# A change to a kernel

A Trainium2 kernel in raw Bass. Each change is traced through the code before it is run; then its result is given, and at the end why.

## The inputs

From the reference program:

~~~python
kernel_name = 'mk_prb_d2_jaxref_r8_60b62a'
~~~

The reference program's inputs, by name, type and shape:

~~~text
L0_attn_hidden_states: float32 [8, 512, 128]
L0_attn_wq: float32 [128, 128]
L0_attn_bq: float32 [128]
L0_attn_wk: float32 [128, 128]
L0_attn_bk: float32 [128]
L0_attn_wv: float32 [128, 128]
L0_attn_bv: float32 [128]
L0_attn_wo: float32 [128, 128]
L0_attn_bo: float32 [128]
L0_ffn_w_router: float32 [128, 8]
L0_ffn_w1: float32 [8, 128, 512]
L0_ffn_b1: float32 [8, 512]
L0_ffn_w2: float32 [8, 512, 128]
L0_ffn_b2: float32 [8, 128]
L1_attn_g1: float32 [128]
L1_attn_Wq: float32 [1024, 128]
L1_attn_Wkv: float32 [128, 128]
L1_attn_Wout: float32 [128, 1024]
L1_attn_g2: float32 [128]
L1_ffn_w_gate: int32 [384, 128]
L1_ffn_w_up: int32 [384, 128]
L1_ffn_w_down: int32 [128, 384]
~~~

## The kernel

This version passes the check below. Parts that the changes do not touch are left out, as marked.

~~~python
from contextlib import ExitStack
import concourse.bass as bass
from concourse import mybir
ALU = mybir.AluOpType
ACT = mybir.ActivationFunctionType
AX = mybir.AxisListType
F32 = mybir.dt.float32
F32R = mybir.dt.float32r
BF16 = mybir.dt.bfloat16
I32 = mybir.dt.int32
U32 = mybir.dt.uint32
P = 128
B = 8
T = 512
E = 128
NT = T // P
# ... lines 17 to 20 left out
HG = 4
G = H0 // HG
# ... lines 23 to 25 left out
BAND = [(0, 384, 0, 128), (0, 512, 0, 0), (0, 512, 1, 0), (128, 384, 1, 0)]
BAND_T = [(0, 384, 0), (0, 512, 384), (0, 512, 896), (128, 384, 1408)]
# ... lines 28 to 30 left out
FC = F0 // P
TT = B * NT
TURN_B = 4
TURNS_B = -(-(TT + NE - 1) // TURN_B)
NS = TURNS_B * TURN_B
# ... lines 36 to 39 left out
H1, D1 = 16, 64
NP = H1 // 2
QB, PB = 3, 4
QSCALE1, NORM_EPS, ROOT_SCALE = 16.0, 1e-12, 4.0
HID = 384
HC = HID // P
DEQUANT = 1.0 / 127.0
DR, AR = 3, 2
PER_N = dict(n_full=11, n_free=11, own=6, var=1, veps=1, rstd=1, xn=1, xcopied=1, halved=8, parted=8,
             k_dma0=16 * HG, k_dma1=16 * HG, k_dma2=16 * HG, k_dma3=16 * HG, lg=1, lge=1, gate=1)
PER_L = dict(d_full=17, d_free=17, own=1, mcol=1)
# ... lines 51 to 61 stand in the diff
N_SORT = 9
class Signal:
    def __init__(self, ctx, nc, phase, name, per):
        self.name = f"{phase}_{name}"
        self.sem = ctx.enter_context(nc.semaphore(self.name))
        self.most = 0
        self.per, self.credit, self.n = per, CREDITED.get(name, 0), 0
    def add(self, k):
        self.n += k
        self.most = max(self.most, self.n)
        return k
    def restart(self):
        self.n = 0
    def at(self, b, k):
        return b * self.per + (k + self.credit)
class Ring:
    def __init__(self, full, free, slots):
        self.full, self.free, self.slots = full, free, slots
        self.number = {}
    def fillable(self, b, what):
        n = self.number.setdefault(what, len(self.number))
        return self.free.at(b, max(n - len(self.slots) + 1, 0))
    def slot(self, what):
        return self.slots[self.number[what] % len(self.slots)]
    def filled(self, b, what):
        return self.full.at(b, self.number[what] + 1)
    def before(self, b, what):
        return self.free.at(b, self.number[what])
    def emptied(self, b, what, before=0):
        return self.free.at(b, max(self.number[what] + 1 - before, 0))
def two_layers(nc, x, wq, bq, wk, bk, wv, bv, wo, bo, w_router, w1, b1, w2, b2,
# ... lines 93 to 95 left out
    with ExitStack() as ctx:
# ... lines 97 to 100 left out
        banks_d = [ctx.enter_context(nc.psum_tensor(f"ring_d{n}", [P, T], F32)) for n in range(DR)]
        gather = ctx.enter_context(nc.psum_tensor("gather", [P, T], F32))
# ... lines 103 to 108 left out
        wq_rep, wk_rep = sb("wq_rep", [P, G, HG, 4, D0]), sb("wk_rep", [P, G, HG, 4, D0])
# ... lines 110 to 118 left out
        ident = sb("ident", [P, P])
# ... lines 120 to 131 left out
        xn, xn_t = sb("xn", [P, NT, E]), sb("xn_t", [P, T])
        stats, mv = sb("stats", [P, NT, 6]), sb("mv", [P, NT, 2])
        veps, rstd = sb("veps", [P, NT]), sb("rstd", [P, NT])
        exponents = sb("exponents", [P, NT + H1])
        full, hi = sb("full", [P, T]), sb("hi", [P, T], F32R)
        k_rows, q_rows = sb("k_rows", [P, G, T], F32R), sb("q_rows", [P, G, T], F32R)
        q_max = sb("q_max", [P, 2, T], F32R)
        rows = sb("rows", [P, H0, T], F32R)
# ... lines 140 to 143 left out
        arena = sb("arena", [P, 16384])
        o_raw, o_t = sb("o_raw", [P, T]), sb("o_t", [P, T])
        rden = sb("rden", [P, NT, HG])
        o_n, acc = sb("o_n", [P, NT, E]), sb("acc", [P, NT, E])
# ... lines 148 to 150 left out
        ksum, klen = sb("ksum", [P, NT]), sb("klen", [P, NT])
        k_stack = k_rows[:, 0:2, :]
        q_sum, q_len, q_rn = sb("q_sum", [P, H1]), sb("q_len", [P, H1]), sb("q_rn", [P, H1])
        probs = arena[:, 0:8 * 2 * HALF0].rearrange("p (h n) -> p h n", h=8)
# ... lines 155 to 162 left out
        x_t = arena[:, b_at + 1536:b_at + 1792].rearrange("p (u t) -> p u t", u=2)
        y_out = arena[:, b_at + 1792:b_at + 2304].rearrange("p (u e) -> p u e", u=TURN_B)
        tile_expert = arena[:, b_at + 2304:b_at + 2304 + NS + 2].bitcast(I32)
        assert b_at + 2304 + NS + 2 <= 16384
        at_place = rows[:, 0:TT * P // T, :].rearrange("p h (a c) -> p (h a) c", c=P)
        spare = rows[:, TT * P // T:, :].rearrange("p h t -> p (h t)")
        parts = spare[:, 0:2 * TT * NS].rearrange("p (t a s) -> p t a s", t=TT, a=2)
        tile_steps, tile_rows = parts[:, :, 0, :], parts[:, :, 1, :]
# ... lines 171 to 183 stand in the diff
        spare = v_aug[:].rearrange("p j h d -> p (j h d)")
        spread_made = spare[:, 0:NP * P].rearrange("p (n d) -> p n d", n=NP)
        v1 = spare[:, 0:NT * D1].rearrange("p (j d) -> p j d", j=NT)
        h1 = spare[:, 256:1792].rearrange("p (c t) -> p c t", c=HC)
        fin = o_t[:].rearrange("p (i e) -> p i e", i=NT)
        rsum = m_cols[:].rearrange("p i h r -> p (i h r)")
        rsum_rows = q_max[:, 0, :]
# ... lines 191 to 196 left out
        ones, before, steps = sort_view(P), sort_view(P), sort_view(TT)
# ... lines 198 to 236 left out
        SB, SR, SC = signals("B", PER_B), signals("R", PER_R), signals("C", PER_C)
        def credit(eng, *names):
            for n in names:
                eng.sem_inc(n.sem, n.credit)
        def phase_end(eng, n):
            eng.drain().then_inc(s_phase, 1)
# ... lines 243 to 248 stand in the diff
        @block.tensor
        def _(pe):
            pe.wait_ge(s_pool, N_POOL)
            def mm(out, lhs, rhs, start=True, stop=True):
                return pe.matmul(out, lhs, rhs, start=start, stop=stop, skip_group_check=True)
            def turn(slot, tile_of, n=NT):
                return [pe.transpose(slot[:, i * P:(i + 1) * P], tile_of(i), ident[:]) for i in range(n)][-1]
            pe.wait_ge(s_set, N_SETUP)
            credit(pe, SA["pv"])
            def turn_x0(b):
                N = SN["N"]
                SN["n_full"].restart()
                pe.wait_ge(SN["xn"].sem, SN["xn"].at(b, 1))
                pe.wait_ge(N.free.sem, N.fillable(b, "xn.T"))
                turn(N.slot("xn.T"), lambda i: xn[:, i, :]).then_inc(N.full.sem, N.full.add(1))
            def project(b, which, g, w):
                N = SN["N"]
# ... lines 266 to 268 left out
            def project_v(b):
                N = SN["N"]
# ... lines 271 to 273 left out
            def route(b):
                N = SN["N"]
# ... lines 276 to 278 left out
            def score_rows(s, t, b, g, i, heads):
                D = s["D"]
                if i == 0 and heads[0] == 0:
                    pe.wait_ge(SN["parted"].sem, SN["parted"].at(b, 2 * g + 2))
                    pe.wait_ge(SN["k_dma"][g].sem, SN["k_dma"][g].at(b, 16 * HG))
                first, many, _, _ = BAND[i]
# ... lines 285 to 291 left out
                pe.wait_ge(D.free.sem, D.fillable(t, ("q_max", g)))
                turn(D.slot(("q_max", g)), lambda i: m_cols[:, i].rearrange("p h r -> p (h r)")).then_inc(D.full.sem, D.full.add(1))
            def attend(b, last):
                s = SA
                D, A = s["D"], s["A"]
                for name in ("d_full", "a_full", "pv"):
                    s[name].restart()
                def score_cols(g, h, half):
                    pe.wait_ge(A.free.sem, A.fillable(b, ("probs", HG * g + h, half)))
                    sl = A.slot(("probs", HG * g + h, half))
                    for j in (2 * half, 2 * half + 1):
                        first, many, at = BAND_T[j]
                        at += 128 if half == 0 else -HALF0
                        ins = mm(sl[:, at:at + many], rows[:, HG * g + h, j * P:(j + 1) * P],
                                 q_max[:, g % 2, first:first + many])
                    ins.then_inc(A.full.sem, A.full.add(1))
                def values(g, js):
                    if js[0] == PV_ORDER[0]:
                        pe.wait_ge(s["masked"].sem, s["masked"].at(b, 2 * HG * (g + 1)))
                        pe.wait_ge(s["g_free"].sem, s["g_free"].at(b, g))
                        pe.wait_ge(SN["n_free"].sem, SN["N"].emptied(b, "v"))
                    for j in js:
                        first, many, at = BAND_T[j]
# ... lines 315 to 319 left out
                        ins.then_inc(s["pv"].sem, s["pv"].add(1))
                def turn_out(g):
                    pe.wait_ge(s["g_free"].sem, s["g_free"].at(b, g + 1))
# ... lines 323 to 328 left out
                        pe.wait_ge(s["q_max"].sem, s["q_max"].at(b, g))
# ... lines 330 to 337 left out
                                pe.wait_ge(s["q_max"].sem, s["q_max"].at(b, g))
# ... lines 339 to 357 left out
                        pe.wait_ge(D.free.sem, D.before(b, ("q_max", 0)))
# ... lines 359 to 405 left out
            def up(b, u):
                pe.wait_ge(s["xt_free"].sem, s["xt_free"].at(b, u + 1))
                pe.wait_ge(s["staged"].sem, s["staged"].at(b, u - 1))
                for c in range(FC):
                    ins = mm(hidden_bank(u, c), staged[:, u, 0:F0].rearrange("p (f c) -> p c f", c=FC)[:, c], x_t[:, u % 2])
                    if (c + 1) % (FC // 2) == 0:
                        ins.then_inc(s["h_full"].sem, s["h_full"].add(1))
            def down(b, u):
                pe.wait_ge(s["h_free"].sem, s["h_free"].at(b, u + 1))
                pe.wait_ge(s["y_free"].sem, s["y_free"].at(b, max(u - 1, 0)))
                for c in range(FC):
                    ins = mm(y_bank(u), hidden[:, u % 2, c],
# ... lines 418 to 442 left out
            def turn_x(b, behind=True):
                s = SR
                R = s["R"]
                if behind:
                    pe.wait_ge(SC["a_free"].sem, SC["A"].emptied(b - 1, ("probs", NP - 1, 2)))
# ... lines 448 to 451 left out
            def project_kv(b):
                R = SR["R"]
                pe.wait_ge(R.free.sem, R.emptied(b, "xa.T"))
                pe.wait_ge(R.free.sem, R.fillable(b, "k|v"))
                sl = R.slot("k|v")
# ... lines 457 to 461 left out
            def first_q(b):
                R = SR["R"]
                for n in range(2):
                    pe.wait_ge(R.free.sem, R.fillable(b, ("q", n)))
                    q_of(n, R.slot(("q", n))).then_inc(R.full.sem, R.full.add(1))
            def turn_k(b):
# ... lines 468 to 477 stand in the diff
                for name in ("d_full", "a_full", "pv"):
                    s[name].restart()
                if not last:
                    SR["r_full"].restart()
                def project_q(n):
                    pe.wait_ge(D.free.sem, D.fillable(b, ("q", n)))
                    q_of(n, D.slot(("q", n))).then_inc(D.full.sem, D.full.add(1))
                def gate_up(c):
                    pe.wait_ge(A.free.sem, A.fillable(b, ("gu", c)))
                    sl = A.slot(("gu", c))
                    [mm(sl[:, n * T:(n + 1) * T], wffn[:, n, c * P:(c + 1) * P], xn_t[:])
# ... lines 489 to 519 stand in the diff
                    pe.wait_ge(D.free.sem, D.fillable(b, ("o", n)))
                    sl = D.slot(("o", n))
                    [mm(sl[D1 * c:D1 * c + D1, j * P:T], v1[:, j, :], p_of(n, c, j), start=(j == 0), stop=(j == NT - 1))
                     for j in range(NT) for c in range(2)][-1].then_inc(D.full.sem, D.full.add(1))
                def sums1(m):
                    if m == 0:
                        pe.wait_ge(s["g_free"].sem, s["g_free"].at(b, 0))
                    for j in range(NT):
                        for h in range(HG):
# ... lines 529 to 544 stand in the diff
                        values1(n - 1)
                        if n % 2 == 0:
                            sums1(n // 2 - 1)
                values1(NP - 1)
                if not last:
                    turn_x(b + 1)
                sums1(NP // 2 - 1)
                pe.wait_ge(s["h1"].sem, s["h1"].at(b, HC))
                pe.wait_ge(D.free.sem, D.fillable(b, "ffn"))
                sl = D.slot("ffn")
# ... lines 555 to 563 left out
                pe.wait_ge(s["g_free"].sem, s["g_free"].at(b, 1))
                pe.wait_ge(s["inverted"].sem, s["inverted"].at(b, 1))
                spread_sums(0)
                spread_sums(1)
                for n in range(NP):
                    if n + 2 < NP:
                        spread_sums(n + 2)
                    pe.wait_ge(D.free.sem, D.emptied(b, ("1/sum", n)))
                    ins = [mm(gather[:, i * P:(i + 1) * P], o1[:, n, i * P:(i + 1) * P], wout1_sb[:, n, :],
                              start=(n == 0 and i == 0), stop=(n == NP - 1)) for i in range(NT)][-1]
                    if n == NP - 1:
# ... lines 575 to 584 stand in the diff
            attend(B - 1, last=True)
        @block.sync
        def _(sp):
            def first(dst, src):
                sp.dma_start(dst, src, allow_slow_non_contiguous=True).then_inc(s_first, 16)
                n_first[0] += 1
            def later(dst, src):
                sp.dma_start(dst, src, allow_slow_non_contiguous=True).then_inc(s_later, 16)
# ... lines 593 to 608 left out
                sp.wait_ge(s["parted"].sem, s["parted"].at(b, 2 * g + 1))
# ... lines 610 to 654 left out
                sp.wait_ge(s["fin"].sem, s["fin"].at(b, 1))
                sp.dma_start(out_d[bass.ds(b, 1)].rearrange("o p i e -> (o p) i e"), fin).then_inc(s["stored"].sem, s["stored"].add(16))
            sp.wait_ge(s["stored"].sem, 16 * B + 1)
        @block.gpsimd
        def _(pool):
# ... lines 660 to 684 left out
                pool.wait_ge(s["var"].sem, s["var"].at(b, k))
                apart(pool)
                pool.tensor_scalar(veps[:], mv[:, :, 1], EPS, None, ALU.add).then_inc(s["veps"].sem, s["veps"].add(1))
                pool.wait_ge(s["veps"].sem, s["veps"].at(b, k))
                pool.tensor_tensor(rstd[:], veps[:], exponents[:, 0:NT], ALU.pow).then_inc(s["rstd"].sem, s["rstd"].add(1))
# ... lines 690 to 696 left out
                pool.wait_ge(s["xn"].sem, s["xn"].at(b, 1))
                pool.tensor_copy(xn_all[:, bass.ds(b * NT, NT), :], xn[:]).then_inc(s["xcopied"].sem, s["xcopied"].add(1))
# ... lines 699 to 703 left out
                        pool.wait_ge(s["A"].free.sem, s["A"].emptied(b, ("probs", h, half)))
# ... lines 705 to 710 left out
                            pattern=[[0, 2], [-1 if half == 0 else 1, P]], channel_multiplier=1 if half == 0 else -1).then_inc(s["masked"].sem, s["masked"].add(1))
# ... lines 712 to 764 left out
                pool.tensor_copy(tokens_now[:], turn).then_inc(SB["turn"].sem, SB["turn"].add(1))
# ... lines 766 to 771 left out
            pool.wait_ge(SB["turn"].sem, SB["turn"].at(0, 1))
# ... lines 773 to 781 left out
                    pool.wait_ge(SB["turn"].sem, SB["turn"].at(b, 1))
# ... lines 783 to 794 left out
                pool.wait_ge(s["added"].sem, s["added"].at(b, 0))
# ... lines 796 to 805 left out
                pool.wait_ge(s["sums"].sem, s["sums"].at(b, k))
                pool.tensor_tensor(q_len[:, 0:2 * NT], q_sum[:, 0:2 * NT], exponents[:, NT:3 * NT],
                                   ALU.pow).then_inc(s["lens"].sem, s["lens"].add(1))
            def k_length(b):
                s = SR
                pool.wait_ge(s["sums"].sem, s["sums"].at(b, 1))
                pool.tensor_tensor(klen[:], ksum[:], exponents[:, NT:2 * NT], ALU.pow).then_inc(s["lens"].sem, s["lens"].add(1))
            def attend(b, last):
                s = SC
                for name in ("veps", "rstd", "lens", "masked"):
                    s[name].restart()
                for name in () if last else ("veps", "rstd", "lens"):
                    SR[name].restart()
                for n in range(NP):
# ... lines 820 to 826 stand in the diff
                            v = arena[:, at + lo:at + lo + 2 * gap].rearrange("p (j t) -> p j t", j=2)[:, :, 0:P]
                            ins = pool.affine_select(out=v, in_=v, compare_op=ALU.is_ge, fill=0.0, base=0,
                                                     pattern=[[0, 2], [1, P]], channel_multiplier=-1)
                        ins.then_inc(s["masked"].sem, s["masked"].add(1))
# ... lines 831 to 852 left out
        def _(act):
# ... lines 854 to 862 left out
            def x_turned0(b):
                N = SN["N"]
# ... lines 865 to 867 left out
            def halve(b, which, g, col, scale):
                s = SN
                N = s["N"]
                act.wait_ge(N.full.sem, N.filled(b, (which, g)))
                act.wait_ge(s["parted"].sem, s["parted"].at(b, 2 * g + (which == "q")))
                sl = N.slot((which, g))
# ... lines 874 to 882 left out
            def attend(b, last):
                s = SA
                A = s["A"]
# ... lines 886 to 888 left out
                    act.wait_ge(s["pv"].sem, s["pv"].at(b, g + 1))
                    if g:
                        act.wait_ge(s["D"].full.sem, s["D"].filled(b, ("o.T", g - 1)))
                    act.activation(o_raw[:], gather[:], ACT.Copy).then_inc(s["g_free"].sem, s["g_free"].add(1))
                for g in range(G):
                    ahead = g + 2 < G or not last
                    b_ahead = b + (g + 2) // G
                    for i in range(HG):
                        h = HG * g + i
                        for half in range(2):
                            act.wait_ge(A.full.sem, A.filled(b, ("probs", h, half)))
                            sl = A.slot(("probs", h, half))
                            if half == 0:
                                act.wait_ge(s["pv"].sem, s["pv"].at(b, max(g - 1, 0)))
# ... lines 903 to 930 left out
            with act.Fori(0, TURNS_B) as b:
                for u in range(TURN_B):
                    act.wait_ge(s["y_full"].sem, s["y_full"].at(b, max(u - 2 + 1, 0)))
                    for c in range(FC):
                        if c % (FC // 2) == 0:
                            act.wait_ge(s["h_full"].sem, s["h_full"].at(b, 2 * u + c // (FC // 2) + 1))
                        ins = act.activation(hidden[:, u % 2, c], hidden_bank(u, c), ACT.Relu,
# ... lines 938 to 941 left out
            def move_x(b):
                s = SR
                s["moved"].restart()
                act.wait_ge(s["r_full"].sem, s["R"].filled(b, "xn.T"))
                act.activation(xn_t[:], s["R"].slot("xn.T"), ACT.Copy).then_inc(s["moved"].sem, s["moved"].add(1))
            def move_kv(b):
                s = SR
                act.wait_ge(s["r_full"].sem, s["R"].filled(b, "k|v"))
                kv = tiles(s["R"].slot("k|v"))
                act.activation(v1, kv[:, :, D1:2 * D1], ACT.Copy)
                act.activation(kf, kv[:, :, 0:D1], ACT.Copy)
# ... lines 953 to 961 stand in the diff
                for n in range(2):
                    act.wait_ge(s["r_full"].sem, s["R"].filled(b, ("q", n)))
                    if n:
                        act.wait_ge(s["sums"].sem, s["sums"].at(b, 2))
                    act.activation(q_sq.rearrange("p g d -> p (g d)"), s["R"].slot(("q", n)),
                                   ACT.Square).then_inc(s["squared"].sem, s["squared"].add(1))
            def attend(b, last):
                s = SC
                D, A = s["D"], s["A"]
                s["a_free"].restart()
                s["squared"].restart()
                def squares(n):
                    act.wait_ge(D.full.sem, D.filled(b, ("q", n)))
                    if n == 2:
                        act.wait_ge(SR["sums"].sem, SR["sums"].at(b, 3))
                    else:
                        act.wait_ge(s["sums"].sem, s["sums"].at(b, n - 2))
                    act.activation(q_sq.rearrange("p g d -> p (g d)"), D.slot(("q", n))[:],
                                   ACT.Square).then_inc(s["squared"].sem, s["squared"].add(1))
                def gate_up(c):
                    act.wait_ge(A.full.sem, A.filled(b, ("gu", c)))
                    sl = A.slot(("gu", c))
                    act.wait_ge(s["h1"].sem, s["h1"].at(b, max(c - 1, 0)))
                    act.activation(gu[:, c % 2, 0, :], sl[:, 0:T], ACT.Tanh, scale=0.5)
# ... lines 986 to 1008 stand in the diff
                    move_x(b + 1)
# ... lines 1010 to 1019 stand in the diff
        @block.vector
        def _(dve):
            def setup(ins):
                ins.then_inc(s_set, 1)
# ... lines 1024 to 1028 left out
            def row_stats(s, src, b):
                for i in range(NT):
                    ins = dve.bn_stats(stats[:, i, :], src(i))
                ins.then_inc(s["own"].sem, s["own"].add(1))
                dve.wait_ge(s["own"].sem, s["own"].at(b, s["own"].n))
                apart(dve)
                for i in range(NT):
                    ins = dve.bn_aggr(mv[:, i, :], stats[:, i, :])
                ins.then_inc(s["var"].sem, s["var"].add(1))
            def row_apply(s, k, src, dst, b):
                dve.wait_ge(s["rstd"].sem, s["rstd"].at(b, k))
                dve.wait_ge(s["var"].sem, s["var"].at(b, k))
                for i in range(NT):
                    ins = dve.tensor_scalar(dst[:, i, :], src(i), mv[:, i, 0:1], rstd[:, i:i + 1], ALU.subtract, ALU.mult)
# ... lines 1043 to 1054 left out
                dve.wait_ge(s["xcopied"].sem, s["xcopied"].at(b, 0))
                row_apply(s, 1, lambda i: x_of(b)[:, i, :], xn, b).then_inc(s["xn"].sem, s["xn"].add(1))
# ... lines 1057 to 1060 left out
                                         in1=full[:], op0=ALU.mult, op1=ALU.add).then_inc(s["parted"].sem, s["parted"].add(1))
            def v_out(b):
                N = SN["N"]
# ... lines 1064 to 1067 left out
            def gate(b):
                s = SN
                N = s["N"]
                dve.wait_ge(N.full.sem, N.filled(b, "logits"))
                lv = N.slot("logits")[:, 0:NT * NE].rearrange("p (i e) -> p i e", i=NT)
                dve.reduce_max(lmx[:], lv, AX.X).then_inc(s["own"].sem, s["own"].add(1))
                dve.wait_ge(s["own"].sem, s["own"].at(b, s["own"].n))
                ins = dve.tensor_tensor(lg[:], lv, lmx[:].unsqueeze(2).to_broadcast([P, NT, NE]), ALU.subtract)
                ins.then_inc(N.free.sem, 1)
                dve.wait_ge(N.free.sem, N.emptied(b, "logits"))
                dve.scalar_tensor_tensor(out=lg2[:], in0=lg[:], scalar=0.0, in1=rev_e[:], op0=ALU.is_ge, op1=ALU.mult).then_inc(s["own"].sem, s["own"].add(1))
                dve.wait_ge(s["own"].sem, s["own"].at(b, s["own"].n))
                dve.reduce_max(cmx[:], lg2[:], AX.X).then_inc(s["lg"].sem, s["lg"].add(1))
                dve.wait_ge(s["lg"].sem, s["lg"].at(b, 1))
                dve.tensor_tensor(hot[:], lg2[:], cmx[:].unsqueeze(2).to_broadcast([P, NT, NE]), ALU.is_equal).then_inc(s["own"].sem, s["own"].add(1))
                dve.wait_ge(s["own"].sem, s["own"].at(b, s["own"].n))
                dve.wait_ge(s["lge"].sem, s["lge"].at(b, 1))
                dve.reduce_sum(lsum[:], lge[:], AX.X).then_inc(s["own"].sem, s["own"].add(1))
                dve.wait_ge(s["own"].sem, s["own"].at(b, s["own"].n))
# ... lines 1087 to 1115 left out
            def attend(b, last):
                s = SA
                D, A = s["D"], s["A"]
# ... lines 1119 to 1315 left out
            x_copied(0, 0)
            x_copied(0, 1)
            with dve.Fori(0, TURNS_B - 1) as b:
# ... lines 1319 to 1325 stand in the diff
                dve.wait_ge(s["own"].sem, s["own"].at(b, s["own"].n))
                dve.reciprocal(dst, length).then_inc(s["own"].sem, s["own"].add(1))
                dve.wait_ge(s["own"].sem, s["own"].at(b, s["own"].n))
            def add_experts(b):
                s = SR
                dve.wait_ge(s["back"].sem, s["back"].at(b, 16 * NT))
                dve.tensor_tensor(y_back, y_back, wgt_all[:, bass.ds(b * NT, NT)].unsqueeze(2).to_broadcast([P, NT, E]),
# ... lines 1333 to 1336 left out
            def x_turned(b):
                R = SR["R"]
# ... lines 1339 to 1341 left out
                dve.tensor_scalar(xa_t[:], R.slot("xa.T"), g1_col[:, 0:1], None, ALU.mult).then_inc(R.free.sem, R.free.add(1))
            def kv_out(b):
                s = SR
                R = s["R"]
                dve.wait_ge(s["moved"].sem, s["moved"].at(b, 2))
                dve.sem_inc(R.free.sem, R.free.add(1))
                dve.reduce_sum(ksum[:], kn, AX.X).then_inc(s["sums"].sem, s["sums"].add(1))
# ... lines 1349 to 1390 stand in the diff
                    if c:
                        dve.wait_ge(s["h1"].sem, s["h1"].at(b, c))
                    dve.scalar_tensor_tensor(out=full[:], in0=gu[:, c % 2, 0, :], scalar=1.0, in1=gu[:, c % 2, 1, :], op0=ALU.add,
                                             op1=ALU.mult).then_inc(s["own"].sem, s["own"].add(1))
                    dve.wait_ge(s["own"].sem, s["own"].at(b, s["own"].n))
                    dve.scalar_tensor_tensor(out=h1[:, c, :], in0=full[:], scalar=0.5, in1=gu[:, c % 2, 2, :],
                                             op0=ALU.mult, op1=ALU.mult).then_inc(s["h1"].sem, s["h1"].add(1))
                def values_out(n):
                    dve.wait_ge(D.full.sem, D.filled(b, ("o", n)))
                    dve.tensor_copy(o1[:, n, :], D.slot(("o", n))[:]).then_inc(D.free.sem, D.free.add(1))
# ... lines 1401 to 1406 stand in the diff
                    if n:
                        values_out(n - 1)
                    if not last and n == 3:
# ... lines 1410 to 1441 left out
                        k_unit(b + 1)
                if not last:
                    q_unit(SR, 1, b + 1)
# ... lines 1445 to 1450 stand in the diff
                dve.wait_ge(s["own"].sem, s["own"].at(b, s["own"].n))
                dve.wait_ge(s["stored"].sem, s["stored"].at(b, 0))
                dve.tensor_tensor(fin, y1, acc[:], ALU.add).then_inc(s["fin"].sem, s["fin"].add(1))
                dve.wait_ge(s["fin"].sem, s["fin"].at(b, 1))
            add_experts(0)
            row_stats(SR, lambda i: x_of(0)[:, i, :], 0)
            row_apply(SR, 1, lambda i: x_of(0)[:, i, :], xn, 0).then_inc(SR["xn"].sem, SR["xn"].add(1))
            dve.wait_ge(SR["xn"].sem, SR["xn"].at(0, 1))
            row_stats(SR, lambda i: xn[:, i, :], 0)
            row_apply(SR, 2, lambda i: xn[:, i, :], xa, 0).then_inc(SR["xa"].sem, SR["xa"].add(1))
            x_turned(0)
            kv_out(0)
            q_sums(SR, 1, 0)
            q_unit(SR, 0, 0)
            q_sums(SR, 2, 0)
# ... lines 1466 to 1471 stand in the diff
        counts = {v.name: (v.most, v.per) for s in (SN, SL, SA, SB, SR, SC) for v in s.values() if isinstance(v, Signal)}
        assert all(n == per for n, per in counts.values()), {k: v for k, v in counts.items() if v[0] != v[1]}
        assert (n_pool[0], n_set[0], n_first[0], n_later[0]) == (N_POOL, N_SETUP_ALL, N_FIRST, N_LATER), \
# ... lines 1475 to 1503 left out
~~~

## The check

Each version is built for the chip and then run in the instruction-level simulator with its race detector on. The run must end, and the outputs must be finite and agree with the reference within bounds. A version can fail by a data race, a semaphore race, a deadlock, NaN or inf, wrong values, a read of memory that it has not written, or a refusal by the build. The simulator fills memory that was never written with NaN and refuses most reads of bytes that still belong to an earlier tile.

## Change 1, to the kernel above

~~~diff
--- before.py
+++ after.py
@@ -51,11 +51,11 @@
 PER_A = dict(d_full=74, d_free=74, a_full=32, a_free=32, own=9, mcol=G, q_max=G, masked=32, pv=G, g_free=G)
 PER_B = dict(xt_full=4, xt_free=4, staged=4, h_full=4 * 2, h_free=4, y_full=4, y_free=4,
              turn=1, in0=16, in1=16, in2=16, in3=16, out0=16, out1=16, out2=16, out3=16)
-PER_R = dict(r_full=7, r_free=7, own=13, var=2, veps=2, rstd=2, xn=1, xa=1, squared=2, sums=3, lens=3, q_n=2, k_n=1, moved=4,
+PER_R = dict(r_full=7, r_free=7, own=9, var=2, veps=2, rstd=2, xn=1, xa=1, squared=2, sums=3, lens=3, k_n=1, moved=4,
              picked=1, back=16 * NT, added=1)
-PER_C = dict(squared=6, d_full=24, d_free=23, a_full=35, a_free=35, own=24, var=1, veps=1, rstd=1,
-             sums=6, lens=6, q_n=6, h1=3, masked=24, pv=4, g_free=2, inverted=1, fin=1, stored=16)
-CREDITED = dict(d_free=1, a_free=1, g_free=1, sums=1, h1=1, r_free=1, added=1, n_free=1, parted=1, q_max=1, xcopied=1, stored=1, pv=1,
+PER_C = dict(squared=6, d_full=24, d_free=23, a_full=34, a_free=34, own=18, var=1, veps=1, rstd=1,
+             sums=6, lens=6, q_lo=8, h1=3, masked=24, pv=4, g_free=2, inverted=1, fin=1, stored=16)
+CREDITED = dict(q_lo=1, d_free=1, a_free=1, g_free=1, sums=1, h1=1, r_free=1, added=1, n_free=1, parted=1, q_max=1, xcopied=1, stored=1, pv=1,
                 xt_free=1, y_full=1, y_free=1, staged=2, out0=1, out1=1, out2=1, out3=1)
 N_POOL, N_SETUP, N_SETUP_ALL, N_FIRST, N_LATER = 23, 17, 19, 29, 10
 N_LATE = 38
@@ -171,13 +171,13 @@
         probs1 = arena[:, 0:10240].rearrange("p (n t) -> p n t", n=PB)
         o1 = arena[:, 10240:14336].rearrange("p (n t) -> p n t", n=NP)
         q_sq = arena[:, 14336:14848].rearrange("p (g d) -> p g d", d=D1)
-        q_n = arena[:, 14848:15360].rearrange("p (g d) -> p g d", d=D1)
+        q_full = arena[:, 14848:15360]
+        q_nat = [t.rearrange("p (g d) -> p g d", d=D1) for t in
+                 (wk_rep[:].rearrange("p g h c d -> p (g h c d)"), o_n[:].rearrange("p i e -> p (i e)"))]
+        k_nat = wq_rep[:].rearrange("p g h c d -> p (g h c d)").rearrange("p (i r d) -> p i r d", i=NT, r=2)
+        q_hi, q_lo = rows[:, 0:QB, :], rows[:, QB:2 * QB, :]
         kf, kn = (arena[:, at:at + 256].rearrange("p (i d) -> p i d", i=NT) for at in (15360, 15616))
         y_back = arena[:, 15872:16384].rearrange("p (i e) -> p i e", i=NT)
-        spare = rows[:, 2 * QB:2 * QB + 4, :].rearrange("p h t -> p (h t)")
-        q_nat = spare.rearrange("p (n g a d) -> p n g a d", n=2, a=2, d=D1)
-        spare = rows[:, 2 * QB + 4:2 * QB + 6, :].rearrange("p h t -> p (h t)")
-        k_nat = spare.rearrange("p (a i r d) -> p a i r d", a=2, i=NT, r=2)
         spare = xn_all[:].rearrange("p t e -> p (t e)")
         gu = spare[:, 0:3072].rearrange("p (n a t) -> p n a t", n=2, a=3)
         y1, xa = (spare[:, at:at + 512].rearrange("p (i e) -> p i e", i=NT) for at in (3072, 3584))
@@ -243,6 +243,8 @@
             eng.wait_ge(s_phase, 5 * n)
         def apart(eng):
             eng.sem_inc(s_apart[0 if eng is nc.vector else 1], 1)
+        def of_half(c):
+            return slice(D1 * c, D1 * c + D1)
         def tiles(slot):
             return slot[:, :].rearrange("p (i e) -> p i e", i=NT)
         block = ctx.enter_context(nc.Block())
@@ -468,10 +470,15 @@
                 s = SR
                 R = s["R"]
                 pe.wait_ge(s["k_n"].sem, s["k_n"].at(b, 1))
-                for a in range(2):
-                    pe.wait_ge(R.free.sem, R.fillable(b, ("k.T", a)))
-                    turn(R.slot(("k.T", a)),
-                         lambda i: k_nat[:, a, i].rearrange("p r d -> p (r d)").bitcast(F32)).then_inc(R.full.sem, R.full.add(1))
+                pe.wait_ge(R.free.sem, R.fillable(b, "k.T"))
+                turn(R.slot("k.T"), lambda i: k_nat[:, i].rearrange("p r d -> p (r d)")).then_inc(R.full.sem, R.full.add(1))
+            def two_heads(n, i):
+                return q_nat[n % 2][:, 2 * i:2 * i + 2, :].rearrange("p g d -> p (g d)")
+            def turn_first_q(b):
+                R = SR["R"]
+                pe.wait_ge(R.free.sem, R.emptied(b, ("q", 0)))
+                pe.wait_ge(R.free.sem, R.fillable(b, "q.T"))
+                turn(R.slot("q.T"), lambda i: two_heads(0, i)).then_inc(R.full.sem, R.full.add(1))
             def attend(b, last):
                 s = SC
                 D, A = s["D"], s["A"]
@@ -489,31 +496,31 @@
                      for n in range(2)][-1].then_inc(A.full.sem, A.full.add(1))
                 def turn_q(n):
                     if n < 2:
-                        pe.wait_ge(SR["q_n"].sem, SR["q_n"].at(b, n + 1))
+                        pe.wait_ge(SR["r_free"].sem, SR["R"].emptied(b, ("q", n)))
                     else:
-                        pe.wait_ge(s["q_n"].sem, s["q_n"].at(b, n - 1))
+                        pe.wait_ge(D.free.sem, D.emptied(b, ("q", n)))
                     pe.wait_ge(A.free.sem, A.fillable(b, ("q.T", n)))
-                    sl = A.slot(("q.T", n))
-                    [pe.transpose(sl[:, c * T + i * P:c * T + (i + 1) * P],
-                                  q_nat[:, n % 2, 2 * i + c].rearrange("p a d -> p (a d)").bitcast(F32), ident[:])
-                     for c in range(2) for i in range(NT)][-1].then_inc(A.full.sem, A.full.add(1))
-                def stacked(out, j, q):
-                    mm(out, k_stack[:, 0, j * P:(j + 1) * P], q, stop=False)
-                    return mm(out, k_stack[:, 1, j * P:(j + 1) * P], q, start=False)
+                    turn(A.slot(("q.T", n)), lambda i: two_heads(n, i)).then_inc(A.full.sem, A.full.add(1))
+                def side_by_side(outs, j, n, first):
+                    for last, (k_part, q_part) in enumerate(((0, q_hi), (0, q_lo), (1, q_hi))):
+                        ins = [mm(outs[c], k_stack[of_half(c), k_part, j * P:(j + 1) * P], q_part[of_half(c), n % QB, first:T],
+                                  start=(last == 0), stop=(last == 2)) for c in range(2)]
+                    return ins
                 def scores(n):
-                    at = 2 * (n % QB)
-                    pe.wait_ge(A.free.sem, A.emptied(b, ("q.T", n)))
+                    pe.wait_ge(s["q_lo"].sem, s["q_lo"].at(b, n + 1))
                     for c in range(2):
                         pe.wait_ge(A.free.sem, A.fillable(b, ("probs", n, c)))
-                        sl = A.slot(("probs", n, c))
-                        stacked(sl[:, 0:512], 0, rows[:, at + c, :])
-                        stacked(sl[:, 512:896], 1, rows[:, at + c, 128:512]).then_inc(A.full.sem, A.full.add(1))
+                    sl = [A.slot(("probs", n, c)) for c in range(2)]
+                    side_by_side([sl[c][:, 0:512] for c in range(2)], 0, n, 0)
+                    for ins in side_by_side([sl[c][:, 512:896] for c in range(2)], 1, n, 128):
+                        ins.then_inc(A.full.sem, A.full.add(1))
+                def late_scores(n):
                     pe.wait_ge(A.free.sem, A.fillable(b, ("probs", n, 2)))
                     sl = A.slot(("probs", n, 2))
-                    stacked(sl[:, 0:512], 2, rows[:, at:at + 2, 256:512])
-                    stacked(sl[:, 512:768], 3, rows[:, at:at + 2, 384:512]).then_inc(A.full.sem, A.full.add(1))
+                    side_by_side([sl[:, c * T:c * T + 256] for c in range(2)], 2, n, 256)
+                    side_by_side([sl[:, c * T + 256:c * T + 384] for c in range(2)], 3, n, 384)[-1].then_inc(A.full.sem, A.full.add(1))
                 def p_of(n, c, j):
-                    at = ((c * 896, 512), (c * 896 + 512, 384), (1792 + c * 256, 256), (2304 + c * 128, 128))[j]
+                    at = ((c * 896, 512), (c * 896 + 512, 384), (1792 + c * 384, 256), (2048 + c * 384, 128))[j]
                     return probs1[:, n % PB, at[0]:at[0] + at[1]]
                 def values1(n):
                     pe.wait_ge(s["masked"].sem, s["masked"].at(b, 3 * (n + 1)))
@@ -529,16 +536,17 @@
                             ins = mm(gather[32 * h:32 * h + 32, j * P:T], pick_sum[:, m, :], p_of(2 * m + h // 2, h % 2, j),
                                      start=(m == 0 and j == 0), stop=(m == NP // 2 - 1 and j == NT - 1))
                     ins.then_inc(s["pv"].sem, s["pv"].add(1))
-                pe.wait_ge(SR["moved"].sem, SR["moved"].at(b, 4))
-                pe.wait_ge(SR["r_free"].sem, SR["R"].emptied(b, ("k.T", 1)))
-                turn_q(0)
+                pe.wait_ge(SR["moved"].sem, SR["moved"].at(b, 3))
+                pe.wait_ge(SR["r_free"].sem, SR["R"].emptied(b, "k.T"))
                 gate_up(0)
+                pe.wait_ge(SR["r_free"].sem, SR["R"].emptied(b, "q.T"))
                 for n in range(NP):
+                    scores(n)
                     if n + 2 < NP:
                         project_q(n + 2)
+                    late_scores(n)
                     if n + 1 < NP:
                         turn_q(n + 1)
-                    scores(n)
                     if n < 2:
                         gate_up(n + 1)
                     if n:
@@ -575,10 +583,12 @@
                         ins.then_inc(D.full.sem, D.full.add(1))
                     if n == NP - 2 and not last:
                         turn_k(b + 1)
+                        turn_first_q(b + 1)
             turn_x(0, behind=False)
             project_kv(0)
             first_q(0)
             turn_k(0)
+            turn_first_q(0)
             pe.wait_ge(s_late, N_LATE)
             with pe.Fori(0, B - 1) as b:
                 attend(b, last=False)
@@ -820,7 +830,7 @@
                     if n + 2 < NP:
                         q_length(s, n + 1, b)
                     at = (n % PB) * 2560
-                    for third, spans in enumerate((((0, 512),), ((896, 512),), ((1792, 256), (2304, 128)))):
+                    for third, spans in enumerate((((0, 512),), ((896, 512),), ((1792, 256), (2176, 256)))):
                         pool.wait_ge(s["A"].free.sem, s["A"].emptied(b, ("probs", n, third)))
                         apart(pool)
                         for lo, gap in spans:
@@ -953,9 +963,14 @@
                 act.activation(kn, kv[:, :, 0:D1], ACT.Square).then_inc(s["moved"].sem, s["moved"].add(1))
             def move_k(b):
                 s = SR
-                for a in range(2):
-                    act.wait_ge(s["r_full"].sem, s["R"].filled(b, ("k.T", a)))
-                    act.activation(k_stack[:, a, :], s["R"].slot(("k.T", a)), ACT.Copy).then_inc(s["moved"].sem, s["moved"].add(1))
+                act.wait_ge(s["r_full"].sem, s["R"].filled(b, "k.T"))
+                act.activation(k_stack[:, 0, :], s["R"].slot("k.T"), ACT.Copy).then_inc(s["moved"].sem, s["moved"].add(1))
+            def move_first_q(b):
+                s = SR
+                act.wait_ge(s["r_full"].sem, s["R"].filled(b, "q.T"))
+                act.wait_ge(SC["q_lo"].sem, SC["q_lo"].at(b, 0))
+                act.activation(q_full, s["R"].slot("q.T"), ACT.Copy)
+                act.activation(q_hi[:, 0, :], s["R"].slot("q.T"), ACT.Copy).then_inc(s["moved"].sem, s["moved"].add(1))
             def first_squares(b):
                 s = SR
                 s["squared"].restart()
@@ -986,23 +1001,31 @@
                     act.activation(gu[:, c % 2, 1:3, :], sl[:].rearrange("p (a t) -> p a t", a=2),
                                    ACT.Copy).then_inc(A.free.sem, A.free.add(1))
                 def q_turned(n):
-                    at = 2 * (n % QB)
                     act.wait_ge(A.full.sem, A.filled(b, ("q.T", n)))
-                    act.activation(rows[:, at:at + 2, :], A.slot(("q.T", n))[:].rearrange("p (h t) -> p h t", h=2),
-                                   ACT.Copy).then_inc(A.free.sem, A.free.add(1))
-                q_turned(0)
+                    act.wait_ge(s["q_lo"].sem, s["q_lo"].at(b, n))
+                    sl = A.slot(("q.T", n))[:, 0:T]
+                    act.activation(q_full, sl, ACT.Copy)
+                    act.activation(q_hi[:, n % QB, :], sl, ACT.Copy).then_inc(A.free.sem, A.free.add(1))
+                def exp_of(n, third):
+                    act.wait_ge(A.full.sem, A.filled(b, ("probs", n, third)))
+                    sl = A.slot(("probs", n, third))
+                    if third == 0:
+                        act.wait_ge(s["pv"].sem, s["pv"].at(b, max(n // 2 - 1, 0)))
+                    if third < 2:
+                        dst, src = probs1[:, n % PB, third * 896:third * 896 + 896], sl[:, 0:896]
+                    else:
+                        dst = probs1[:, n % PB, 1792:2560].rearrange("p (c t) -> p c t", c=2)
+                        src = sl[:].rearrange("p (c t) -> p c t", c=2)[:, :, 0:384]
+                    act.activation(dst, src, ACT.Exp).then_inc(A.free.sem, A.free.add(1))
                 gate_up(0)
                 for n in range(NP):
+                    exp_of(n, 0)
+                    exp_of(n, 1)
                     if n + 2 < NP:
                         squares(n + 2)
+                    exp_of(n, 2)
                     if n + 1 < NP:
                         q_turned(n + 1)
-                    for third, (lo, hi_, width) in enumerate(((0, 896, 896), (896, 1792, 896), (1792, 2560, 768))):
-                        act.wait_ge(A.full.sem, A.filled(b, ("probs", n, third)))
-                        sl = A.slot(("probs", n, third))
-                        if third == 0:
-                            act.wait_ge(s["pv"].sem, s["pv"].at(b, max(n // 2 - 1, 0)))
-                        act.activation(probs1[:, n % PB, lo:hi_], sl[:, 0:width], ACT.Exp).then_inc(A.free.sem, A.free.add(1))
                     if n < 2:
                         gate_up(n + 1)
                 if not last:
@@ -1010,10 +1033,12 @@
                     move_kv(b + 1)
                     first_squares(b + 1)
                     move_k(b + 1)
+                    move_first_q(b + 1)
             move_x(0)
             move_kv(0)
             first_squares(0)
             move_k(0)
+            move_first_q(0)
             with act.Fori(0, B - 1) as b:
                 attend(b, last=False)
             attend(B - 1, last=True)
@@ -1319,7 +1344,7 @@
                 run_experts(b, last=False)
             run_experts(TURNS_B - 1, last=True)
             phase_end(dve, 2)
-            credit(dve, SC["d_free"], SC["g_free"], SC["sums"], SC["h1"], SR["added"], SR["r_free"], SR["sums"])
+            credit(dve, SC["d_free"], SC["g_free"], SC["sums"], SC["h1"], SC["q_lo"], SR["added"], SR["r_free"], SR["sums"])
             def inverse(s, length, dst, k, b, scale):
                 dve.wait_ge(s["lens"].sem, s["lens"].at(b, k))
                 dve.tensor_scalar(length, length, scale, NORM_EPS, ALU.mult, ALU.max).then_inc(s["own"].sem, s["own"].add(1))
@@ -1349,42 +1374,44 @@
             def k_unit(b):
                 s = SR
                 inverse(s, klen[:], ksum[:], 1, b, 1.0)
-                dve.scalar_tensor_tensor(out=kn, in0=kf, scalar=ROOT_SCALE, in1=ksum[:].unsqueeze(2).to_broadcast([P, NT, D1]),
-                                         op0=ALU.mult, op1=ALU.mult).then_inc(s["own"].sem, s["own"].add(1))
-                dve.wait_ge(s["own"].sem, s["own"].at(b, s["own"].n))
-                twice = kn.unsqueeze(2).to_broadcast([P, NT, 2, D1])
-                dve.tensor_copy(k_nat[:, 0], twice).then_inc(s["own"].sem, s["own"].add(1))
-                dve.wait_ge(s["own"].sem, s["own"].at(b, s["own"].n))
-                dve.tensor_tensor(k_nat[:, 1], twice, k_nat[:, 0].bitcast(F32), ALU.subtract).then_inc(s["k_n"].sem, s["k_n"].add(1))
+                for r in range(2):
+                    ins = dve.scalar_tensor_tensor(out=k_nat[:, :, r, :], in0=kf, scalar=ROOT_SCALE,
+                                                   in1=ksum[:].unsqueeze(2).to_broadcast([P, NT, D1]), op0=ALU.mult, op1=ALU.mult)
+                ins.then_inc(s["k_n"].sem, s["k_n"].add(1))
             def q_sums(s, k, b):
                 dve.wait_ge(s["squared"].sem, s["squared"].at(b, k))
                 dve.reduce_sum(q_sum[:, 0:2 * NT], q_sq, AX.X).then_inc(s["sums"].sem, s["sums"].add(1))
             def q_unit(s, n, b):
                 ring, k = (s["R"], n) if s is SR else (s["D"], n - 2)
                 inverse(s, q_len[:, 0:2 * NT], q_rn[:, 0:2 * NT], k + 2 if s is SR else k + 1, b, QSCALE1)
-                if k:
-                    dve.wait_ge(s["q_n"].sem, s["q_n"].at(b, k))
+                if n == 2:
+                    dve.wait_ge(SR["r_full"].sem, SR["R"].filled(b, "q.T"))
+                elif n > 2:
+                    dve.wait_ge(SC["a_full"].sem, SC["A"].filled(b, ("q.T", n - 2)))
                 dve.scalar_tensor_tensor(
-                    out=q_n, in0=ring.slot(("q", n))[:, :].rearrange("p (g d) -> p g d", d=D1), scalar=QSCALE1 * ROOT_SCALE,
+                    out=q_nat[n % 2], in0=ring.slot(("q", n))[:, :].rearrange("p (g d) -> p g d", d=D1), scalar=QSCALE1 * ROOT_SCALE,
                     in1=q_rn[:, 0:2 * NT].unsqueeze(2).to_broadcast([P, 2 * NT, D1]), op0=ALU.mult,
                     op1=ALU.mult).then_inc(ring.free.sem, ring.free.add(1))
-                dve.wait_ge(ring.free.sem, ring.emptied(b, ("q", n)))
-                if n > 1:
-                    dve.wait_ge(SC["a_full"].sem, SC["A"].filled(b, ("q.T", n - 2)))
-                dve.tensor_copy(q_nat[:, n % 2, :, 0, :], q_n).then_inc(s["own"].sem, s["own"].add(1))
-                dve.wait_ge(s["own"].sem, s["own"].at(b, s["own"].n))
-                dve.tensor_tensor(q_nat[:, n % 2, :, 1, :], q_n, q_nat[:, n % 2, :, 0, :].bitcast(F32),
-                                  ALU.subtract).then_inc(s["q_n"].sem, s["q_n"].add(1))
+            def q_low(n):
+                s = SC
+                dve.tensor_tensor(q_lo[:, n % QB, :], q_full, q_hi[:, n % QB, :].bitcast(F32),
+                                  ALU.subtract).then_inc(s["q_lo"].sem, s["q_lo"].add(1))
             def k_turned(b):
                 R = SR["R"]
+                dve.wait_ge(SR["moved"].sem, SR["moved"].at(b, 3))
+                dve.tensor_tensor(k_stack[:, 1, :], R.slot("k.T"), k_stack[:, 0, :].bitcast(F32),
+                                  ALU.subtract).then_inc(R.free.sem, R.free.add(1))
+            def first_q_turned(b):
+                R = SR["R"]
                 dve.wait_ge(SR["moved"].sem, SR["moved"].at(b, 4))
-                dve.sem_inc(R.free.sem, R.free.add(2))
+                dve.sem_inc(R.free.sem, R.free.add(1))
+                q_low(0)
             def attend(b, last):
                 s = SC
                 D, A = s["D"], s["A"]
-                for name in ("d_free", "own", "var", "sums", "q_n", "h1", "g_free", "inverted", "fin"):
+                for name in ("d_free", "own", "var", "sums", "q_lo", "h1", "g_free", "inverted", "fin"):
                     s[name].restart()
-                for name in () if last else ("r_free", "own", "var", "xn", "xa", "sums", "q_n", "k_n", "added"):
+                for name in () if last else ("r_free", "own", "var", "xn", "xa", "sums", "k_n", "added"):
                     SR[name].restart()
                 def silu_up(c):
                     dve.wait_ge(A.free.sem, A.emptied(b, ("gu", c)))
@@ -1401,6 +1428,10 @@
                 for n in range(NP):
                     if n + 2 < NP:
                         q_sums(s, n + 1, b)
+                    if n + 1 < NP:
+                        dve.wait_ge(A.free.sem, A.emptied(b, ("q.T", n + 1)))
+                        q_low(n + 1)
+                    if n + 2 < NP:
                         q_unit(s, n + 2, b)
                     if n < 3:
                         silu_up(n)
@@ -1445,6 +1476,8 @@
                     k_turned(b + 1)
                 dve.wait_ge(D.full.sem, D.full.at(b, s["d_full"].per))
                 row_stats(s, lambda i: gather[:, i * P:(i + 1) * P], b)
+                if not last:
+                    first_q_turned(b + 1)
                 row_apply(s, 1, lambda i: gather[:, i * P:(i + 1) * P], y1, b).then_inc(s["g_free"].sem, s["g_free"].add(1))
                 dve.wait_ge(s["g_free"].sem, s["g_free"].at(b, 2))
                 dve.tensor_tensor(y1, y1, g2_all[:].unsqueeze(1).to_broadcast([P, NT, E]), ALU.mult).then_inc(s["own"].sem, s["own"].add(1))
@@ -1466,6 +1499,7 @@
             k_unit(0)
             q_unit(SR, 1, 0)
             k_turned(0)
+            first_q_turned(0)
             with dve.Fori(0, B - 1) as b:
                 attend(b, last=False)
             attend(B - 1, last=True)
~~~

### Trace

1. The hunks, in order.
- PER and CREDITED: R `own` 13→9, `q_n` removed; C `a_full`/`a_free` 35→34, `own` 24→18, `q_n` removed, `q_lo=8` added with credit 1.
- Views: `q_full` replaces `q_n`; `q_nat` moves to `wk_rep` and `o_n`, `k_nat` to `wq_rep`; `q_hi`, `q_lo` are `rows` 0:3 and 3:6.
- PE: one `k.T`, a new `q.T` in R, 64-row score matmuls with three terms, `late_scores`, new loop order.
- Pool: mask spans of the last third.
- ACT: `move_k`, `move_first_q`, `q_turned`, `exp_of`.
- DVE: credit, `k_unit`, `q_unit`, `q_low`, `k_turned`, `first_q_turned`.

2. Counts. A receives `gu` 3, `probs` 24 and `q.T` 1..7 (7), so 34. R receives xn.T, xa.T, k|v, q0, q1, k.T, q.T, so 7. `moved`: xn.T, kv, k, q, so 4. R `own` loses two in `k_unit` and one in each of two `q_unit` calls: 13−4=9. C loses one in six calls: 24−6=18. `q_lo` restarts at the top of DVE `attend`, then gets q_low(1..7) and q_low(0) for b+1: most is 8. All agree.

3. `q_lo` values: at(b,k)=8b+k+1. Credit gives 1, q_low(0) gives 2=at(0,1), which `scores(0)` waits for. q_low(7) gives 9=at(1,0), which `move_first_q(1)` waits for; q_low(0) for b=1 gives 10=at(1,1). Only DVE increments it, so no other increment can meet the waits.

4. Sizes of the views. `k_nat` needs 4·2·64=512 floats, `q_nat` 8·64=512. `o_n` is [P,4,128]=512. The definitions of G and D0 are partly left out; E=128 with H0 heads of D0 gives G·HG·D0=128, times 4 is 512. `wk_rep`, `wq_rep` belong to the layer-0 projections, and the phase barrier `eng.wait_ge(s_phase, 5 * n)` stands before this phase. Whether any left-out line reads them later is not printed.

5. Data layout. `two_heads(n, i)` takes groups 2i and 2i+1, so a transpose puts head c on partitions 64c:64c+64 and token tile i on columns i·128. `k_nat[:, i]` repeats k in r=0,1, so both halves of `k_stack` hold k. Part 0 is the rounded value, part 1 is `R.slot("k.T")` minus it. The three terms give hi·hi + hi·lo + lo·hi; only lo·lo is dropped, which is tiny.

6. PSUM of the row tiles. Could the two row tiles write the same bank together? The Trainium skill's PSUM page says different row tiles may not write one bank at once. In `scores`, c=0 goes to one A slot and c=1 to the other; in `late_scores`, c=0 is columns 0:384 and c=1 columns 512:896, two different 2 KiB banks. Within one call only one row tile writes in each bank; between the calls PE waits for the slot with `A.fillable`. The start of j=3 clears bits in the bank of j=2, whose group already got `stop`, so its data stay. No collision follows.

7. Widths: `first:T` with 0, 128, 256, 384 gives 512, 384, 256, 128; the outputs are 0:512, 512:896, 256 wide and 128 wide. `for ins in side_by_side(...)` walks the two last matmuls, one increment per head. Loop variable `last` is local to `side_by_side`.

8. Probabilities. The last third copies (c, 0:384) from stride 512 to 1792+384c. `p_of` j=2 is 1792+384c, j=3 is 2048+384c. The masks need the first 128 columns of each: 1792, 2048, 2176, 2432. Spans (1792,256) and (2176,256) give exactly these. The slice ends at 2688, past 2560, but `[:, :, 0:P]` touches only up to 2560. ACT reads no unwritten PSUM column.

9. A ring order. PE: gu0=0, probs(0,0)=1, (0,1)=2, (0,2)=3, q.T1=4, gu1=5, probs(1,0)=6. ACT frees gu0, probs 0, 1, 2, q.T1, gu1: the same order. `scores` calls both `fillable`s before `slot`; (1,1)=7 needs 6 frees, through gu1, freed at the end of ACT trip 0. (2,1) needs gu2 freed, which waits `h1` 1 from DVE trip 0. No cycle.

10. Loop dependencies. PE trip m waits q_lo m+1, made by DVE trip m−1 after q.T m was freed in ACT trip m−1. `turn_q(m+1)` waits `q_unit(m+1)`, DVE trip m−1 (q1 for m=0 is in R). DVE trip m needs squares(m+2), which ACT does in trip m after exp(m,1), with D filled before `late_scores`. D order q2, q3, o0, q4, o1: trip 3 q5 (number 5) needs 3 frees, o0 included, freed in DVE trip 1. Trip 7 has no projection. It runs.

11. Is anything overwritten early? `q_nat[0]` at n=2 waits R `q.T` full; n>2 waits A full of q.T n−2. For b+1, q0 and q1 follow DVE's wait on q.T7 freed. `q_full`: `q_turned(n)` waits q_lo n, so q_low(n−1) is done. `q_hi[n%3]` and `q_lo[n%3]` are rewritten after q.T n filled, which PE issues after scores(n−3); the TensorE page states matmuls complete in order. `k_stack` for b+1 follows turn_k, after all scores. `k_nat` for b+1 follows DVE's earlier wait in `k_turned`. These close.

12. R against A banks. `gate_up(0)` is issued before R `q.T` is emptied. Does it share a bank? `turn_x` waits on `SC["a_free"]`, so R lives on A's banks; the slot list is left out. With four one-bank slots, q.T is number 6, slot 2, in A slot 1, while gu0 takes A slot 0 (banks of q1 and k.T, both freed by then). Then `emptied(b, "q.T")` stands before `scores(0)`. A different list would matter, but no printed line shows one.

13. DVE tail. `k_turned(b+1)` waits moved 3; `first_q_turned` waits moved 4, which needs turn_first_q, issued at n=NP−2 after q0 was freed. Besides q.T filled, `move_first_q` itself waits only for `q_lo` at(b+1,0). No cycle. `q_low` inputs are both SBUF on all partitions and start in the same quadrant. The removed waits in `q_unit` guarded reads of `q_n`, which are gone; its reader is now PE, behind the ring's free.

14. Weighing. No fault is found on printed lines. The riskiest new access is `gate_up(0)` beside R's q.T; it is closed by the `k.T` emptied wait and, for slot 1, by the `q.T` emptied wait before `scores(0)`, given the four-slot list. The left-out slot list and uses of the reused buffers hold the remaining risk. The forecast is a pass.

Verdict before the run: it passes the check (chance of passing: 84 in 100).

### Result

The version failed with a semaphore race.

~~~text
SemaphoreRace: DVE (I-6237) increments semaphore 168:R_r_free from 7 to 8 and is not ordered after PE (I-6884)'s wait for it >= 7, which can be met by DVE (I-6233) (incremented it to 6), DVE (I-6235) (incremented it to 7) and also by DVE (I-6233) (incremented it to 6) and this update: on hardware the wait may pass after either.
~~~

## Trying a fix

All the increments named come from DVE. With `r_free` credited 1 and 7 slots filled per batch, `q_unit(SR, 1, 0)` raises `R_r_free` to 6 (I-6233), the `tensor_tensor` of `k_turned(0)` to 7 (I-6235), and the `sem_inc` of `first_q_turned(0)` to 8 (I-6237). PE's wait for 7 (I-6884) is `emptied(b, "k.T")` in `attend`. The new `first_q_turned` waits only for `moved` 4, an ACT count that does not depend on the subtraction's completion. Its `sem_inc` can therefore land while the subtraction still writes `k_stack[:, 1, :]`; 6 plus this update then meets PE's wait. The change made `k_turned`'s plain `sem_inc` an engine increment with a bare one behind it. The `sem_inc` must be ordered after the `k.T` free. A wait inside `first_q_turned` does this for both callers. `kv_out`'s `sem_inc` is already safe: its `moved` 2 follows PE's wait for `xa.T` emptied.

~~~diff
--- before.py
+++ after.py
@@ -1405,4 +1405,5 @@
                 R = SR["R"]
                 dve.wait_ge(SR["moved"].sem, SR["moved"].at(b, 4))
+                dve.wait_ge(R.free.sem, R.emptied(b, "k.T"))
                 dve.sem_inc(R.free.sem, R.free.add(1))
                 q_low(0)
~~~

DVE now waits until `R_r_free` reaches 7 before it adds the eighth count, so PE's wait for 7 can be met only after the subtraction of `k_turned`. The wait is on DVE's own earlier instruction, so it closes no cycle, and no count or space changes. The remaining risk is a second fault that this one hid: likely places are the waits removed from `q_unit`, the left-out slot lists and the left-out uses of the reused buffers. Chance of passing: 73 in 100.

The patched version passed the check.

The run confirms the added wait in the simulator; the patched version was not run on a chip. It cures the fault, with nothing of the change taken back: `q_low(0)` already stood behind the subtraction in DVE's order. In the loop `row_stats`, with its wait for `own`, stands between the two releases, so the prologue is where the wait is needed. No other printed place needs mending.

## Why change 1 failed

The rule behind the message is this: where a wait is for at least a value and the increments are of equal size, as here, an increment that the wait did not count must be ordered after the wait or after the increments that it counted. The fix uses the second way. The sentence "The `sem_inc` must be ordered after the `k.T` free" is therefore stricter than the rule, since an order after PE's wait would also do. The Trainium skill's PSUM page agrees for hardware: the sequencer waits for earlier instructions to be dispatched, not completed. Before the change, `q_unit` waited for `ring.emptied(b, ("q", n))` behind q1's engine increment, and k.T's two releases were one bare `sem_inc`.

On a chip the same early pass is possible. `scores(0)` stays behind value 8, which needs both releases; only `gate_up(0)` is exposed. Damage there depends on which banks it shares with k.T, which the left-out slot list decides, and on timing (not run).

The trace in hindsight. Step 3 tested whether different increments could meet a wait only for `q_lo`; the same question was never put to `r_free`. Its reason, "Only DVE increments it, so no other increment can meet the waits", is also unsound: increments of one engine can still meet one wait in either order when one of them is bare. Step 12 then counted k.T's bank as "freed by then", and step 14 rested on "the `k.T` emptied wait"; both assume that value 7 proves k.T's release. Step 13 quoted the wait for moved 4 and asked only about a cycle.

The printed code showed the gap: the `.then_inc` in `k_turned` is followed in the prologue by a bare `sem_inc` on the same semaphore, and the chain behind `moved` 4 goes back to `emptied(b, ("q", 0))` and a slot, not to k.T's release.

Step 13 was also too narrow in saying that the removed waits guarded reads of `q_n`. `dve.wait_ge(ring.free.sem, ring.emptied(b, ("q", n)))` also ordered q1's engine increment before the old `dve.sem_inc(R.free.sem, R.free.add(2))`. Step 14's closing of `gate_up(0)` falls with step 12 and holds only in the patched version.

To carry over. When a change makes an engine instruction release one ring slot and a bare `sem_inc` on the same semaphore release the next, check each wait that counts the first release but not the second. The bare increment must be ordered after that wait, or after the completion of the engine instruction and the other increments that the wait counts. Do this for each semaphore whose incrementing instructions or neighbouring waits changed.
